# A change to a kernel

A Trainium2 kernel in Tile. Each change is traced through the code before it is run; then its result is given, and at the end why.

## The inputs

From the reference program:

~~~python
kernel_name = 'mk_xattn_seq_d2_seqx_r2_b4c051'
~~~

The reference program's inputs, by name, type and shape:

~~~text
x: float32 [4, 1024, 512]
ctx_1024: float32 [4, 64, 512]
L0_xattn_Wq_s: float32 [16, 512, 32]
L0_xattn_bq_s: float32 [16, 32]
L0_xattn_Wk_s: float32 [16, 512, 32]
L0_xattn_bk_s: float32 [16, 32]
L0_xattn_Wv_s: float32 [16, 512, 32]
L0_xattn_bv_s: float32 [16, 32]
L0_xattn_W1: float32 [512, 512]
L0_xattn_b1: float32 [512]
L0_xattn_g1: float32 [512]
L0_xattn_be1: float32 [512]
L0_xattn_Wq_c: float32 [16, 512, 32]
L0_xattn_bq_c: float32 [16, 32]
L0_xattn_Wk_c: float32 [16, 512, 32]
L0_xattn_bk_c: float32 [16, 32]
L0_xattn_Wv_c: float32 [16, 512, 32]
L0_xattn_bv_c: float32 [16, 32]
L0_xattn_W2: float32 [512, 512]
L0_xattn_b2: float32 [512]
L0_xattn_g2: float32 [512]
L0_xattn_be2: float32 [512]
L0_xattn_g3: float32 [512]
L0_xattn_be3: float32 [512]
L0_xattn_Wf1: float32 [512, 2048]
L0_xattn_bf1: float32 [2048]
L0_xattn_Wf2: float32 [2048, 512]
L0_xattn_bf2: float32 [512]
L1_xattn_Wt: float32 [512, 512]
L1_xattn_bt: float32 [512]
L1_xattn_Wv: float32 [512, 512]
L1_xattn_bv: float32 [512]
L1_xattn_Wg: float32 [512, 1024]
L1_xattn_bg: float32 [512]
L1_xattn_gamma: float32 [512]
L1_xattn_beta: float32 [512]
~~~

## The kernel

This version passes the check below. Parts that the changes do not touch are left out, as marked.

~~~python
import math
from contextlib import ExitStack
import concourse.bass as bass
import concourse.tile as tile
from concourse import mybir
from concourse._compat import with_exitstack
from concourse.masks import make_identity
F32 = mybir.dt.float32
FR = mybir.dt.float32r
AF = mybir.ActivationFunctionType
ALU = mybir.AluOpType
AX = mybir.AxisListType
PSUM = bass.MemoryType.PSUM
DRAM = bass.MemoryType.DRAM
P = 128
B, T, C, H = 4, 1024, 512, 16
DH = C // H
S = 64
FF = 4 * C
NC = C // P
NF = FF // P
TG = 512
NJ = TG // P
NG = T // TG
NT = T // P
HG = P // DH
EPS = 1e-5
QSCALE = math.sqrt(DH)
# ... lines 29 to 31 left out
Z = {'eb0': ['st', 's', 'st'], 'eb1': ['s', 'st'], 'tn': 0, 'alf': 30, 'spf': 2, 'vo': 0, 'ring': 5, 'rq': 'scalar', 'pf': 30, 'gt': 0, 'ge': ['vector', 'scalar', 'gpsimd'], 'gw': 1, 'chain': [(0, 0), (0, 1)], 'wst': 1, 'p4f': 0.75, 'sp0': 1, 'a0': 1.5, 'dv1': [1, 3, 5, 7], 'sn': 0, 'stay2': 4, 'jm': 2, 'banks': ['tp', 'tp', 'mm', 'mm'], 'tail': 'g0 S g1 D t4 t5 g2 t6 t7 g3 g4 g5 g6 g7', 'za': [0, 0, 0, 0, 0, 0, 0, 1], 'ba': [0, 0, 0, 0, 0, 1, 1, 1], 'hp': 500, 'grp': 2, 'grp0': 0, 'lag': 1, 's': 4, 'f': 0, 'st': 3, 'av': 1, 'tpm': 's', 'den': 'st', 'main': 1.0, 'ahead0': 1.5, 'ahead1': 1.5, 'phi0': 10, 'phi1': 10, 'dv': [], 'mp': 2, 'ahead_l': 1.5, 'spread': 1, 'amg': 1, 'amt': 1, 'sa1': 1, 'w2l': 0, 'a2k': 16, 'a2': 5, 'a2s': 4, 'xp': 12, 'late': [0.38, 0.25, 0.12, 0.25], 'tpl': 6, 'fill': 1.0, 'so0': 10, 'so1': 20, 'so2': 0, 'den_at': 0, 'o3': [0, 3, 1, 2], 'o9': [0, 7, 1, 6, 2, 5, 4, 3], 'o5': [0, 5, 1, 4, 2, 3], 'o7': [0, 7, 2, 1, 3, 6, 4, 5], 'val': {(0, 1): (1, 0), (1, 1): (0, 1), (2, 0): (1, 1)}, 'lat': [0.2, 1.0, 0], 'pt': 7, 'per': 1, 'den_add': 'p', 'dve': 1}
COLS = ["bq_s", "bk_s", "bv_s", "g1", "be1", "g2", "be2", "bq_c", "bk_c", "g3", "be3", "bt", "bv1", "bf1"]
COL_AT = {name: NC * i for i, name in enumerate(COLS)}
NCOLS = NC * (len(COLS) - 1) + NF
ROWS = ["b1", "b2", "bv_c", "bf2", "gamma", "beta", "bg", "bv1"]
def raw(ap):
    return ap.bitcast(F32)
@with_exitstack
def decoder_then_fusion(ctx: ExitStack, tc: tile.TileContext, x, ctxT, cols, rows,
# ... lines 41 to 53 left out
    def split(hi, lo, src, uid, lo_eng=None):
        latest["hi"] = nc.scalar.copy(hi, src).ins
        (lo_eng or nc.vector).tensor_tensor(lo, src, hi, ALU.subtract)
    def split_biased(hi, lo, src, bias):
        nc.scalar.activation(hi, src, AF.Identity, bias=bias)
        nc.vector.scalar_tensor_tensor(lo, src, bias, hi, ALU.add, ALU.subtract)
    def load_split(pool, stage, w, name, sign=1.0, eng=None, tag="stage", width=C):
        k, n = w.shape[0] // P, w.shape[1]
        hi = pool.tile([P, k, n], FR, tag=f"{name}_hi", name=f"{name}_hi")
        lo = pool.tile([P, k, n], FR, tag=f"{name}_lo", name=f"{name}_lo")
        for c in range(k):
            for m in range(0, n, C):
                st = stage.tile([P, width], F32, tag=tag, name=f"st_{name}_{c}_{m}")[:, :C]
                (eng or nc.sync).dma_start(st, chunks(w)[:, c, m : m + C])
                at = slice(m, m + C)
                nc.scalar.activation(hi[:, c, at], st, AF.Copy, scale=sign)
                if sign == 1.0:
                    nc.vector.tensor_tensor(lo[:, c, at], st, hi[:, c, at], ALU.subtract)
                else:
                    nc.vector.scalar_tensor_tensor(lo[:, c, at], st, sign, hi[:, c, at],
                                                   ALU.mult, ALU.subtract)
        return hi, lo
    def products(ps, a, b, n_terms, a_at, b_at, begun=False):
        last = n_terms - 1
        for c in range(n_terms):
            for k, (i, j) in enumerate(((0, 0), (0, 1), (1, 0))):
                nc.tensor.matmul(ps, a_at(a[i], c), b_at(b[j], c), start=not begun and c == 0 and k == 0,
                                 stop=c == last and k == 2)
    def product_steps(psum_of, a, b, a_at, b_at, width, end):
        held = {}
        def step(c):
            if c == 0:
                held["ps"] = psum_of()
            for k, (i, j) in enumerate(((0, 0), (0, 1), (1, 0))):
                nc.tensor.matmul(held["ps"], a_at(a()[i], c), b_at(b()[j], c),
                                 start=c == 0 and k == 0, stop=c == NC - 1 and k == 2)
            if c == NC - 1:
                end(held["ps"])
        per = Z["per"]
        def steps(c):
            for i in range(c, c + per):
                step(i)
        return [(3 * width * per, lambda c=c: steps(c)) for c in range(0, NC, per)]
    def run(*streams, speed=None, sooner=None):
        speed = [v for v, s in zip(speed or [1.0] * len(streams), streams) if s]
        sooner = [v for v, s in zip(sooner or [0] * len(streams), streams) if s]
        streams = [s for s in streams if s]
        left = [sum(t for t, _ in s) or 1 for s in streams]
        total, at = list(left), [0] * len(streams)
        while any(i < len(s) for i, s in zip(at, streams)):
            k = min((k for k in range(len(streams)) if at[k] < len(streams[k])),
                    key=lambda k: (1 - left[k] / total[k]) / speed[k])
            t, f = streams[k][at[k]]
            if sooner[k]:
                with tc.high_priority(offset=sooner[k]):
                    f()
            else:
                f()
            left[k] -= t
            at[k] += 1
    def behind(*engines):
        stack = ExitStack()
        for eng in engines:
            last = next(i for i in reversed(nc.cur_bb.bb.instructions) if i.engine == eng.engine)
            stack.enter_context(tc.issue_after(last))
        return stack
    ident = const.tile([P, P], F32, tag="ident", name="ident")
    make_identity(nc, ident)
    ident_r = const.tile([P, P], FR, tag="ident_r", name="ident_r")
# ... lines 123 to 128 left out
    for i, name in enumerate(("bq_s", "bq_c")):
        nc.vector.tensor_scalar(nbq[:, i * NC : (i + 1) * NC],
                                colv[:, COL_AT[name] : COL_AT[name] + NC], -1.0, None, ALU.mult)
    def col(name, c):
        at = COL_AT[name] + c
        return colv[:, at : at + 1]
    latest = {}
    def moments(src, uid):
        stats = small.tile([P, nc.vector.BN_STATS_DIM], F32, tag="stats", name=f"stats_{uid}")
        nc.vector.bn_stats(stats, src)
# ... lines 139 to 142 left out
        latest["rstd"] = nc.gpsimd.tensor_tensor(rstd, rstd, neg_half, ALU.pow).ins
        return mv[:, 0:1], rstd
    def normalise(dst, src, uid):
        mean, rstd = moments(src, uid)
        nc.vector.tensor_scalar(dst, src, mean, rstd, ALU.subtract, ALU.mult)
    groups = [(b, n) for b in range(B) for n in range(NG)]
    def dram_tiles(name, keys, shape):
# ... lines 150 to 156 stand in the diff
    inv_dram = dram_tiles("invd", groups, [H, TG])
    tiles_all = [(b, i) for b in range(B) for i in range(NT)]
    x2_dram = dram_tiles("x2", tiles_all, [P, C])
    x3_dram = dram_tiles("x3", tiles_all, [P, C])
    wm_dram = dram.tile([P, 2, NC, C], F32, tag="wm_d", name="wm_d")
    side_dram = dram.tile([3, B, C], F32, tag="side_d", name="side_d")
    gate_bias_dram = dram.tile([1, C], F32, tag="gb_d", name="gb_d")
# ... lines 164 to 166 left out
    class Stream:
# ... lines 168 to 170 left out
        def fill(self):
            while len(self.tiles) < min(len(self.sources), self.used + self.slots):
                src = self.sources[len(self.tiles)]
                t = self.pool.tile([P, C], F32, tag="chunk", name=f"chunk_{len(self.tiles)}", bufs=self.slots)
                t = t[:, : src.shape[-1]]
                getattr(nc, Z["rq"]).dma_start(t, src)
# ... lines 177 to 182 left out
    def setup_sources():
# ... lines 184 to 186 left out
        side = every(chunks(WvT), wgv, wt)
        main = every(ct, chunks(Wk_c), chunks(Wv_c))
        return [w[:, c] for c in range(NC) for w in (wt, wgt)] + every(ct) + (side + main if Z["vo"] else main + side)
    def setup(psum, rows_pool, stream):
        held = {}
# ... lines 192 to 195 left out
        def halve(pool, name, tag, c):
            if c == 0:
                held[name] = [pool.tile([P, NC, C], FR, tag=f"{tag}{k}", name=f"{name}{k}") for k in range(2)]
            hi, lo = held[name]
            stream.take(lambda src: split(hi[:, c], lo[:, c], src, f"{name}_{c}"))
        def halve_small(name, src):
            shape = [P, NC, src.shape[-1]]
            parts = [rows_pool.tile(shape, FR, tag=f"{name}{k}", name=f"{name}{k}") for k in range(2)]
            nc.vector.tensor_copy(parts[0], src)
            nc.vector.tensor_tensor(parts[1], src, parts[0], ALU.subtract)
            held[name] = parts
        def put(ps, m, bias, dst, uid):
            out_row = rows_pool.tile([P, C], F32, tag="side", name=f"side_{uid}", bufs=2)
            if bias is None:
                nc.vector.tensor_copy(out_row[:m], ps[:m])
            else:
                nc.vector.tensor_tensor(out_row[:m], ps[:m], held[bias][:m], ALU.add)
            held[f"row_{uid}"] = out_row
            nc.sync.dma_start(dst, out_row[:m])
        def across(a, m, w, bias, dst, uid):
            return product_steps(lambda: psum(f"psp_{uid}")[:m], lambda: held[a], lambda: held[w],
                                 lambda t, c: t[:, c, :], lambda t, c: t[:, c, :], C,
                                 lambda ps: put(ps, m, bias, dst, uid))
        def across_raw(a, m, bias, dst, uid):
            def step(c):
                if c == 0:
                    held["ps"] = psum(f"psp_{uid}")[:m]
                stream.take(lambda w: nc.tensor.matmul(held["ps"], held[a][:, c, :], w, start=c == 0, stop=c == NC - 1))
                if c == NC - 1:
                    put(held["ps"], m, bias, dst, uid)
            return [(4 * C, lambda c=c: step(c)) for c in range(NC)]
        def matrix(pool):
            def loads():
# ... lines 229 to 235 left out
            def pool_context(c):
                stream.take(lambda src: nc.vector.tensor_reduce(
                    held["pooled"][:, c], src.rearrange("p (b s) -> p b s", s=S), AX.X, ALU.add))
                if c == NC - 1:
                    nc.vector.tensor_scalar(held["pooled"], held["pooled"], 1.0 / S, None, ALU.mult)
            def merged(ps, o):
                parts = [rows_pool.tile([P, C], FR, tag=f"wm{k}", name=f"wm{k}_{o}") for k in range(2)]
                split(parts[0], parts[1], ps, f"wm_{o}")
                for k in range(2):
                    nc.sync.dma_start(wm_dram[:, k, o], raw(parts[k]))
            steps = [(0, lambda c=c, name=name: halve(pool, name, name, c)) for c in range(NC) for name in ("wt", "wgt")]
            steps += [(0, loads)] + [(0, lambda c=c: pool_context(c)) for c in range(NC)]
# ... lines 248 to 252 left out
        def context(pool):
            def load_context(c):
                if c == 0:
                    held["kcT"] = pool.tile([P, NC, B * S], F32, tag="kcT", name="kcT_a")
                    held["ct"] = [pool.tile([P, NC, B * S], FR, tag=f"ct{k}", name=f"ct{k}") for k in range(2)]
                hi, lo = held["ct"]
                stream.take(lambda src: split(hi[:, c], lo[:, c], src, f"ct_{c}"))
            def keys(ps, g):
                nc.vector.tensor_scalar(held["kcT"][:, g], ps, col("bk_c", g), None, ALU.add)
# ... lines 262 to 277 left out
        def vision():
            def turn():
# ... lines 280 to 286 left out
            def constant():
                ps = psum("pag0")
                for c in range(NC):
                    nc.tensor.matmul(ps[:1, :B], col("bt", c), held["vpT"][:, c, :], start=c == 0,
# ... lines 291 to 294 left out
            steps = across_raw("pooled", B, "bv1", side_dram[0], "v") + [(16, turn)]
# ... lines 296 to 298 left out
    def self_attention(ph):
        QST, KST = 3, 4
        STACK_ORDER = ["qs2", "ks0", "ks1", "qs0", "qs1", "ks2", "ks3"]
        stacks = {}
        for w in STACK_ORDER:
            stk = ph.enter_context(tc.tile_pool(name=f"stk_{w}", reuse_waits="tile", bufs=1))
            stacks[w] = stk.tile([P, HG, TG], FR, tag=w, name=w)
# ... lines 306 to 319 left out
        xp = fronts_of.enter_context(tc.tile_pool(name="xp_a", reuse_waits="tile", bufs=4))
        xnp = fronts_of.enter_context(tc.tile_pool(name="xn_a", reuse_waits="tile", bufs=1))
        qkp = fronts_of.enter_context(tc.tile_pool(name="qk_a", reuse_waits="tile", bufs=2))
        early_banks, psum_count = list(Z["eb0"]), []
        def psum(name):
            kind = early_banks[len(psum_count) % len(early_banks)]
            psum_count.append(name)
# ... lines 327 to 335 left out
        ones = cst.tile([P, DH], F32, tag="ones", name="ones")
        nc.gpsimd.memset(ones, 1.0)
        KS, KM = 3 * DH, 3 * DH + 2
        q_stacks = [stacks[f"qs{i}"] for i in range(QST)]
        k_stacks = [stacks[f"ks{i}"] for i in range(KST)]
        def ones_rows():
            with tc.issue_after(latest["rstd"]):
                for t in k_stacks:
                    nc.gpsimd.memset(raw(t[KS:KM]), 1.0)
        AHEAD = 4
        LATENCY = Z["lat"]
        xn = {}
        def front(b, n):
            uid = f"s{b}_{n}"
            hs = []
            def load(j):
                i = n * NJ + j
                t = xp.tile([P, C], F32, tag="x", name=f"x_{b}_{i}")
                nc.sync.dma_start(t, x[b, i * P : (i + 1) * P, :])
                normalise(t, t, f"{uid}_{j}")
                hs.append(t)
            def turn(c):
                if c == 0:
                    xn[b, n] = [xnp.tile([P, NC, TG], FR, tag=f"xn{n}_{k}", name=f"xn{k}_{uid}") for k in range(2)]
                parts = xn[b, n]
                tp = psum(f"tpn_{uid}_{c}")
                for j, t in enumerate(hs):
                    nc.tensor.transpose(tp[:, j * P : (j + 1) * P], t[:, c * P : (c + 1) * P], ident)
                with tc.issue_after(latest["hi"]) if c and (b, n) in Z["chain"] else ExitStack():
                    nc.scalar.activation(tp, tp, AF.Identity, bias=col("be1", c), scale=col("g1", c))
                split(parts[0][:, c, :], parts[1][:, c, :], tp, f"{uid}_{c}")
            return [(0, lambda j=j: load(j)) for j in range(NJ)], [(TG, lambda c=c: turn(c)) for c in range(NC)]
# ... lines 368 to 374 left out
        def columns(tiles, n):
            at = [j for j, tile in enumerate(tiles) if tile // NJ == n]
            if not at:
                return None
            first = tiles[at[0]] % NJ
            return slice(at[0] * P, (at[-1] + 1) * P), slice(first * P, (first + len(at)) * P)
        sources = {"k": (Wk_s, 1.0), "q": (Wq_s, -1.0), "v": (Wv_s, 1.0)}
        slices = {}
        def weight_slice(which, i, w):
            t = wp.tile([P, 2, NC, w], FR, tag=f"w{w}", name=f"w{which}_{i}", bufs=None if w == P else 1)
            if (which, i) in slices:
                nc.sync.dma_start(raw(t), slices[which, i])
                return t
            src, sign = sources[which]
# ... lines 389 to 393 left out
            nc.sync.dma_start(st, chunks(src)[:, :, i * w : (i + 1) * w])
            nc.scalar.activation(t[:, 0], st, AF.Copy, scale=sign)
            nc.vector.scalar_tensor_tensor(t[:, 1], st, sign, t[:, 0], ALU.mult, ALU.subtract)
            slices[which, i] = dram.tile([P, 2, NC, w], F32, tag=f"w{which}{i}", name=f"w{which}{i}")
            nc.sync.dma_start(slices[which, i], raw(t))
            return t
        ws = {}
        def values(b, n, half):
# ... lines 402 to 409 left out
            for j in range(NJ):
                steps += product_steps(
                    lambda j=j: psum(f"pv_{b}_{n}_{half}_{j}")[:, : C // 2],
                    lambda: xn[b, n], lambda: [ws["v"][:, 0], ws["v"][:, 1]],
# ... lines 414 to 416 left out
        def project(b, n, g):
            steps = []
            for which, to in (("k", k_dram), ("q", q_dram)):
# ... lines 420 to 422 left out
                def end(ps, which=which, to=to):
                    parts = [qkp.tile([P, TG], FR, tag=f"part{k}", name=f"{which}{k}_{b}_{n}_{g}")
                             for k in range(2)]
                    bias = col("bk_s", g) if which == "k" else nbq[:, g : g + 1]
                    split_biased(parts[0], parts[1], ps, bias)
                    moves = [(to[b, n, g], slice(0, TG), slice(0, TG))] if which == "k" else [
                        (to[b, h, g], *shared) for h, tiles in enumerate(tiles_of(b, g))
# ... lines 430 to 437 stand in the diff
                    lambda which=which: [ws[which, g][:, 0], ws[which, g][:, 1]], lambda: xn[b, n],
                    lambda a, c: a[:, c, :], lambda a, c: a[:, c, :], TG, end)
            return steps
        units = [(b, g, h, tiles) for b in range(B) for g in range(NC) for h, tiles in enumerate(tiles_of(b, g))]
        order = list(range(KST))
        k_at, k_held, q_at, v_at, v_held = {}, [None] * KST, {}, {}, set()
# ... lines 444 to 449 stand in the diff
            for m, key in enumerate(keys_of(u)):
                if key in k_held:
                    slot = k_held.index(key)
# ... lines 453 to 462 stand in the diff
            if (b, g) not in v_at:
                v_at[b, g] = vp.tile([P, NT, P], F32, tag="v", name=f"v_{b}_{g}")
            new = [key[2] for key in keys_of(u) if key not in v_held]
            v_held.update(keys_of(u))
            if new:
# ... lines 468 to 476 stand in the diff
            def begin():
                held["top"] = small.tile([P, HG, NJ, NG], F32, tag="top", name=f"top_{u}", bufs=2)
                held["least"] = small.tile([P, HG, NJ], F32, tag="least", name=f"least_{u}", bufs=2)
            def width(tile, m):
                return min(TG, (tile + 1) * P - m * TG)
            def scores(r, j, m):
                w = width(tiles[j], m)
                sc = ps_s.tile([P, TG], F32, tag="s", name=f"s_{u}_{r}_{j}_{m}")
                nc.tensor.matmul(sc[:, :w], q_at[u][:KS, r, j * P : (j + 1) * P],
                                 k_at[u, m][:KS, r, :w], start=True, stop=True)
                far = tiles[j] >= NJ
                dst = held["top"][:, r, j, m : m + 1] if far else held["least"][:, r, j : j + 1]
                if m == tiles[j] // NJ:
                    nc.vector.tensor_tensor_reduce(sc[:, :w], sc[:, :w], mask[:, TG - w :],
                                                   1.0, TOP, ALU.add, ALU.min, dst)
                else:
                    nc.vector.tensor_reduce(dst, sc, AX.X, ALU.min)
            steps = [(0, begin)]
            for r in range(HG):
# ... lines 496 to 499 left out
        def put_maxima(u, top, least):
            tiles, qs = units[u][3], q_at[u]
            far = [j for j, tile in enumerate(tiles) if tile >= NJ]
            if far:
                nc.vector.tensor_reduce(least[:, :, far[0] :], top[:, :, far[0] :], AX.X, ALU.min)
            rows = HG * NJ
            tp = ps_of[Z["tpm"]][0].tile([rows, P], F32, tag=ps_of[Z["tpm"]][1], name=f"tpm_{u}")
            nc.tensor.transpose(tp, least.rearrange("p r j -> p (r j)"), ident)
            mT = [small.tile([rows, P], FR, tag=f"mT{k}", name=f"mT{k}_{u}", bufs=1) for k in range(2)]
            nc.vector.tensor_scalar(mT[0], tp, -1.0, None, ALU.mult)
            nc.vector.scalar_tensor_tensor(mT[1], tp, -1.0, mT[0], ALU.mult, ALU.subtract)
            for k in range(2):
                nc.scalar.dma_start(raw(qs[KS + k : KS + k + 1].rearrange("p r (j q) -> p (r j) q", q=P)),
                                    raw(mT[k]))
        def attend(u):
# ... lines 515 to 519 left out
            def exps(kb, r, m):
# ... lines 521 to 527 left out
                for i in range(m):
                    nc.tensor.matmul(st[:, i], k_at[u, kb // NJ][:KM, r + i, (kb % NJ) * P : (kb % NJ + 1) * P],
                                     q_at[u][:KM, r + i, c0:], start=True, stop=True)
                for i in range(0, m, 2):
                    k = min(m, 2)
                    at = (r + i) % 2
                    nc.scalar.activation(held[kb][(r + i) // 2][:, at : at + k, c0:], st[:, i : i + k], AF.Exp,
                                         scale=-QSCALE)
                done = r + m
                for i in range(HG // 2):
# ... lines 538 to 544 left out
            def weigh_all(kbs):
                if kbs[0] == order[0]:
                    held["av"] = ps_av.tile([P, TG], F32, tag="av", name=f"av_{u}")
                    todo = [(kb, r) for kb in kbs for r in range(HG)[::-1]]
                else:
                    todo = [(kb, r) for kb in kbs[::-1] for r in range(HG)[::-1]]
                if kbs[-1] == last:
                    todo = [(kb, r) for kb in sorted(kbs, key=lambda k: k == last) for r in range(HG)[::-1]]
                def one(kb, r):
                    c0 = first_col[kb]
                    return nc.tensor.matmul(held["av"][r * DH : (r + 1) * DH, c0:],
                                            v_at[b, g][:, kb, r * DH : (r + 1) * DH],
                                            held[kb][r // 2][:, r % 2, c0:], start=kb == order[0], stop=kb == last)
                if Z["hp"]:
                    lead = todo[0]
                    first = one(*lead).ins
                    with tc.issue_after(first), tc.high_priority(offset=Z["hp"]):
                        for at in todo[1:]:
                            one(*at)
                else:
                    for at in todo:
                        one(*at)
                for kb in kbs:
                    weigh(kb)
            def weigh(kb):
                c0 = first_col[kb]
                if kb != order[0]:
                    spare = u + Z["spf"] - len(units)
                    for i, (t, p) in enumerate(zip(held[0], held[kb])):
# ... lines 574 to 581 left out
            def sums():
                den = ps_of[Z["den"]][0].tile([P, TG], F32, tag=ps_of[Z["den"]][1], name=f"den_{u}")
                for r in range(HG)[::-1]:
                    nc.tensor.matmul(den[r * DH : (r + 1) * DH, :], ones, held[0][r // 2][:, r % 2, :],
# ... lines 586 to 588 left out
                for n in range(NG):
                    if shared := columns(tiles, n):
                        nc.sync.dma_start(den_dram[b, n][g * HG : (g + 1) * HG, shared[1]], dens[::DH, shared[0]])
# ... lines 592 to 594 left out
            due = {sum(len(a) for a in groups_of[: i + 1]) - 1 + Z["lag"]: a for i, a in enumerate(groups_of)}
            steps = []
            for i in range(len(order) + Z["lag"]):
                if i < len(order):
# ... lines 599 to 601 left out
                    steps += [(m * w, lambda kb=kb, r=r, m=m: exps(kb, r, m)) for r in range(0, HG, m)]
                if i in due:
                    kbs = due[i]
                    steps.append((4 * sum(TG - first_col[kb] for kb in kbs), lambda kbs=kbs: weigh_all(kbs)))
            return steps, [(5 * TG, sums)]
        pieces = []
        fronts = {at: front(*at) for at in groups}
        for b, g, n in [(b, g, n) for b in range(B) for g in range(NC) for n in range(NG)]:
# ... lines 610 to 623 left out
            pieces.append(piece)
        def loads(u, since):
            return [(0, lambda: load_stacks(u, since))]
        run(pieces[0])
        early_banks[:] = Z["eb1"]
        load_stacks(0, 0)
        run(maxima(0), pieces[1] + loads(1, 0), speed=(Z["sp0"], 1))
        k = int(len(pieces[AHEAD]) * Z["p4f"])
        pieces[AHEAD + 1] = pieces[AHEAD][k:] + pieces[AHEAD + 1]
        pieces[AHEAD] = pieces[2] + pieces[3] + loads(2, 0) + pieces[AHEAD][:k]
        early_banks[:] = ["s"]
        current = []
        def switch(name):
            def step():
                while current:
                    current.pop().__exit__(None, None, None)
                if name:
                    current.append(tc.tile_pool(name=name, bufs=1, reuse_waits="tile"))
                    step.pool = current[-1].__enter__()
            step.tile = lambda *a, **kw: step.pool.tile(*a, **kw)
            return step
        def late_steps():
            rows_pool = ph.enter_context(tc.tile_pool(name="rows_a", bufs=1, reuse_waits="tile"))
            matrix, context, vision = setup(psum, rows_pool, stream)
            steps = []
            parts = list(zip(("matrix", "context", None), (matrix, context, vision), LATENCY))
            for name, part, wait in [parts[i] for i in ((0, 2, 1) if Z["vo"] else (0, 1, 2))]:
# ... lines 651 to 664 left out
        begun = []
        before, first_late = [], len(units) - AHEAD
        for u in range(len(units)):
# ... lines 668 to 671 left out
            ahead, begun = begun, []
            if not ahead and u + 1 < len(units):
                ahead = maxima(u + 1)
            if u and u + 2 < len(units) and Z["phi%d" % n]:
                begun = maxima(u + 2)
                k = Z["phi%d" % n]
                first = begun[: k]
                first.insert(Z["tpl"], ahead.pop())
                ahead, begun = ahead + first, begun[k:]
# ... lines 681 to 695 left out
    def cross_attention(ph):
        def pool(name, bufs=1, **kw):
            return ph.enter_context(tc.tile_pool(name=f"{name}_x", bufs=bufs, reuse_waits="tile", **kw))
        w1p, rowp, hp, wqp, xnp, wts = pool("w1"), pool("row"), pool("hp", 4), pool("wq"), pool("xn"), pool("wts")
# ... lines 700 to 710 left out
        def parts_of(name, uid, bufs=1):
# ... lines 712 to 715 left out
        def self_parts(b, n):
            uid = f"x{b}_{n}"
            flat = "h (a t) -> (h a) t"
# ... lines 719 to 724 left out
            def divide(g):
                inv = avp.tile([P, TG], F32, tag="inv", name=f"inv_{uid}_{g}")
                src = inv_dram[b, n].rearrange("(g r) t -> g r t", r=HG)
# ... lines 728 to 736 left out
        def self_end(b, n):
# ... lines 738 to 752 left out
            def turn(c):
# ... lines 754 to 756 left out
                xn = held["xn"]
# ... lines 758 to 765 left out
            loads = [(0, lambda j=j: load(j)) for j in range(NJ)]
# ... lines 767 to 772 left out
            turns = [(TG, lambda c=c: turn(c)) for c in range(NC)]
# ... lines 774 to 780 left out
        def cross(b, n):
# ... lines 782 to 785 left out
            def spread_keys():
                for r in range(HG):
                    at = slice(r * DH, (r + 1) * DH)
                    block = [t[at, :, r * S : (r + 1) * S] for t in keys]
                    nc.vector.tensor_copy(block[0], kcT[at, :, b, :])
                    nc.vector.tensor_tensor(block[1], kcT[at, :, b, :], block[0], ALU.subtract)
            def scores(j, half):
                uid = f"c{b}_{n * NJ + j}_{half}"
                sc = ps_sc.tile([P, HH, S], F32, tag="sc", name=f"sc_{uid}")
                flat = sc.rearrange("p h s -> p (h s)")
                for k in range(2):
                    g = half * 2 + k
                    products(flat[:, k * HG * S : (k + 1) * HG * S], qT, keys, 1,
# ... lines 799 to 803 left out
                if half:
                    nc.vector.tensor_scalar(top, top, QSCALE, None, ALU.mult)
                    for h in range(HH):
                        nc.scalar.activation(pr[:, h], sc[:, h], AF.Exp, scale=-QSCALE,
                                             bias=top[:, h : h + 1], accum_out=den[:, h : h + 1])
                else:
                    nc.vector.tensor_tensor(pr, sc, top.unsqueeze(2).to_broadcast([P, HH, S]), ALU.subtract)
# ... lines 811 to 816 left out
            def turn(j, half):
# ... lines 818 to 825 left out
            def weigh(j, half):
# ... lines 827 to 830 left out
                for k in range(4)[::-1]:
                    m = half * 4 + k
                    r = (m % 2) * 2 * DH
                    nc.tensor.matmul(av[r : r + 2 * DH, (m // 2) * P : (m // 2 + 1) * P],
                                     vbd[:, b, m, :], pT[:, k, :], start=True, stop=True)
                if half:
                    ca = [ptp.tile([P, NC, P], FR, tag=f"ca{k}", name=f"ca{k}_{uid}", bufs=2)
                          for k in range(2)]
                    flat = [t.rearrange("p c q -> p (c q)") for t in ca]
                    split(flat[0], flat[1], av, uid)
# ... lines 841 to 852 left out
            for k in range(len(halves) + 5):
                if k < len(halves):
                    steps.append((3 * C, lambda at=halves[k]: scores(*at)))
                if 0 <= k - 2 < len(halves):
                    steps.append((2 * C, lambda at=halves[k - 2]: turn(*at)))
                if 0 <= k - 3 < len(halves):
                    steps.append((2 * C, lambda at=halves[k - 3]: weigh(*at)))
# ... lines 860 to 862 left out
        ends = [self_end(*at) for at in groups] + [([], [], [], [])] * 3
        run(ends[0][0] + ends[0][1])
        wqc = load_split(wqp, xp, Wq_c, "wqc", sign=-1.0, eng=nc.scalar, tag="x")
        if Z["a2"] >= 3:
            run(ends[1][0])
        kcT = wts.tile([P, NC, B, S], F32, tag="kcT", name="kcT")
        nc.sync.dma_start(kcT.rearrange("p c b s -> p (c b s)"), kc_dram)
        kbd = [[wts.tile([P, NC, HG * S], FR, tag=f"kbd{k}_{i}", name=f"kbd{k}_{i}") for k in range(2)]
               for i in range(2)]
        for pair in kbd:
            for t in pair:
                nc.gpsimd.memset(raw(t), 0.0)
        vbd = wts.tile([P, B, H // 2, 2 * DH], F32, tag="vbd", name="vbd")
        nc.gpsimd.memset(vbd, 0.0)
        for b in range(B):
            for k in range(2):
                src = vc_dram[b * S : (b + 1) * S, :].rearrange("s (n r d) -> s n r d", r=2, d=DH)
                nc.sync.dma_start(vbd[k * S : (k + 1) * S, b, :, k * DH : (k + 1) * DH], src[:, :, k, :])
        gate = ExitStack()
        k = Z["a2k"]
        run(ends[1][1][:k])
        if Z["a2"] == 5:
            run(ends[1][1][k:], ends[0][2])
            if Z["gt"] == 1:
                gate = behind(*(getattr(nc, e) for e in Z["ge"]))
            run(ends[0][3])
        else:
            run(ends[0][2] + ends[0][3], ends[1][1][k:])
        if Z["gt"] == 2:
            gate = behind(*(getattr(nc, e) for e in Z["ge"]))
        w2 = []
        def load_w2():
            w2.extend(load_split(wts, xp, W2, "w2", eng=nc.scalar, tag="x"))
        if Z["gw"]:
            with gate:
                load_w2()
                run(ends[2][0])
            run(ends[1][2])
        else:
            load_w2()
            with gate:
                run(ends[2][0])
            run(ends[1][2])
        for k, at in enumerate(groups):
            later = list(ends[k + 1][3]) + ends[k + 2][2]
            for i, step in enumerate(ends[k + 3][0]):
                later.insert(2 * i, step)
            steps = cross(*at)
            if k == 0 and Z["w2l"]:
                steps.insert(Z["w2l"], (0, load_w2))
            run(steps, ends[k + 2][1] + later, speed=(1.5,1.0))
    coupling = [const.tile([P, NT], F32, tag=f"coupling_{b}", name=f"coupling_{b}") for b in range(B)]
    gate_dram = dram_tiles("gd", tiles_all, [P, C])
    def feed_forward(ph):
        def pool(name, bufs=1, **kw):
            return ph.enter_context(tc.tile_pool(name=f"{name}_f", bufs=bufs, reuse_waits="tile", **kw))
        xp, xnp, gz, t512 = pool("xp", 4), pool("xn"), pool("gz", 4), pool("t512", 2)
# ... lines 920 to 931 left out
        kept_pools = {(w, f): pool(f"wf{w}_{f}") for f in range(NF) for w in (1, 2) if f < STAY[w]}
        wp = pool("w", 2)
        kept, slices = {}, {}
        def weight(which, f):
# ... lines 936 to 938 left out
            t = (kept_pools[which, f] if stay else wp).tile([P, 2, C], FR, tag=f"wf{which}", name=f"wf{which}_{f}")
            if (which, f) in slices:
                nc.sync.dma_start(raw(t), slices[which, f])
# ... lines 942 to 947 left out
            else:
                eng.dma_start(st, Wf2[f * P : (f + 1) * P, :])
            split(t[:, 0], t[:, 1], st, f"wf{which}_{f}")
            if stay:
                kept[which, f] = t
            else:
# ... lines 954 to 959 stand in the diff
            def load(j):
                t = xp.tile([P, C], F32, tag="x", name=f"h_{uid}_{j}")
                nc.sync.dma_start(t, x2_dram[b, n * NJ + j])
                normalise(t, t, f"{uid}_{j}")
# ... lines 964 to 971 stand in the diff
                    nc.tensor.transpose(tp[:, j * P : (j + 1) * P], t[:, c * P : (c + 1) * P], ident)
                nc.scalar.activation(tp, tp, AF.Identity, bias=col("be3", c), scale=col("g3", c))
                split(xn[0][:, c, :], xn[1][:, c, :], tp, f"{uid}_{c}")
            return ([(C, lambda j=j: load(j)) for j in range(NJ)],
                    [(TG, lambda c=c: turn(c)) for c in range(NC)], held)
        ys, early = {}, []
        def at_end(b):
# ... lines 979 to 985 stand in the diff
                if n == 0:
                    rows_at["agree"] = t512.tile([P, C], F32, tag="agree", name=f"agree_{b}", bufs=1)
                    nc.sync.dma_start(rows_at["agree"], side_dram[2, b : b + 1, :].to_broadcast([P, C]))
                for j in range(NJ):
                    y = xp.tile([P, C], F32, tag="y", name=f"y_{uid}_{j}", bufs=5)
                    nc.sync.dma_start(y, x2_dram[b, n * NJ + j])
# ... lines 992 to 1002 stand in the diff
                    w[1, f] = weight(1, f).rearrange("p k (c h) -> p k c h", c=NC)
                    w[2, f] = weight(2, f)
                return [(0, load)] + product_steps(
                    lambda: bank("mm", f"ph_{uid}_{f}"),
                    lambda: [w[1, f][:, 0], w[1, f][:, 1]], lambda: xn["xn"],
                    lambda w, c: w[:, c, :], lambda t, c: t[:, c, :], TG, lambda ps: hidden(ps, f))
            def second(f):
                def step(j):
                    if f == 0:
                        acc.append(ps_acc.tile([P, C], F32, tag="acc", name=f"acc_{uid}_{j}"))
                    last = f == NF - 1
                    with tc.issue_after(done[-1]) if done else ExitStack():
                        for m, (i0, i1) in enumerate(((0, 0), (0, 1), (1, 0))):
                            mm = nc.tensor.matmul(acc[j], held[f][i0][:, j * P : (j + 1) * P], w[2, f][:, i1],
                                                  start=f == 0 and m == 0, stop=last and m == 2)
                    if last:
                        if Z["jm"] and (b, n) == groups[-1]:
                            done.append(mm.ins)
                        end(j)
                return [(3 * C, lambda j=j: step(j)) for j in range(NJ)]
            def end(j):
                i = n * NJ + j
                y = ys[b, i]
# ... lines 1026 to 1045 stand in the diff
            for c in range(NC):
                nc.tensor.transpose(tp[:, c * P : (c + 1) * P], ys[b, i][:, c * P : (c + 1) * P], ident)
            split(*xT, tp.rearrange("p (c q) -> p c q", c=NC), uid)
        def gates(b, n):
            steps = []
            for j in range(NJ):
                i, held = n * NJ + j, {}
                uid = f"o{b}_{i}"
                def turn(i=i, held=held, uid=uid):
                    held["xT"] = [t2.tile([P, NC, P], FR, tag=f"xT{k}", name=f"xT{k}_{uid}", bufs=2)
                                  for k in range(2)]
                    turned(b, i, held["xT"])
                def end(ps, i=i, uid=uid):
                    gp = t2.tile([P, C], F32, tag="gp", name=f"gp_{uid}")
                    nc.vector.tensor_tensor(gp, ps, rows_at["gb"], ALU.add)
                    nc.sync.dma_start(gate_dram[b, i], gp)
                steps += [(2 * C, turn)] + product_steps(
# ... lines 1063 to 1065 left out
        def routing(b):
# ... lines 1067 to 1079 left out
            nc.scalar.activation(rw, cp, AF.Exp, bias=top, accum_out=den)
# ... lines 1081 to 1086 left out
            for k, name in enumerate(("vision", "vgate")):
                rows_at[name] = t2.tile([P, C], F32, tag=name, name=f"{name}_{b}")
# ... lines 1089 to 1095 left out
        def fuse(b, i, gate, g, z, z_eng=None, at_once=False, sooner=0):
# ... lines 1097 to 1104 left out
            nc.vector.scalar_tensor_tensor(g, g, mean, rows_at["gamma"], ALU.subtract, ALU.mult)
# ... lines 1106 to 1110 left out
            nc.sync.dma_start(out[b, i * P : (i + 1) * P, :], g)
        def finish():
            b = B - 1
            zs = []
            for i in range(NT - NJ):
                z = gz.tile([P, C], F32, tag="z", name=f"z_o{b}_{i}")
                nc.sync.dma_start(z, x3_dram[b, i])
# ... lines 1118 to 1124 stand in the diff
            def gate(i):
                kind = ["acc"] * NJ + Z["banks"]
                ps = ps_acc.tile([P, C], F32, tag="acc", name=f"pg_o{b}_{i}") if i < NJ else bank(kind[i], f"pg_o{b}_{i}")
                nc.tensor.matmul(ps, rows_at["ones_r"], rows_at["gb_r"], start=True, stop=False)
                products(ps, xTs[i], rows_at["wm"], NC, lambda t, c: t[:, c, :], lambda w, c: w[:, c, :], begun=True)
                gs[i] = ps
            behind = ExitStack()
            for item in Z["tail"].split():
                if item in "SD":
                    behind.close()
                    behind.enter_context(tc.issue_after(spread if item == "S" else summed))
                elif item[0] == "g":
                    gate(int(item[1]))
                else:
                    i = int(item[1])
                    turned(b, i, xTs[i])
            behind.close()
            for i in range(NT):
                g = (gz if i % 2 else xp).tile([P, C], F32, tag="g" if i % 2 else "x", name=f"g_o{b}_{i}")
                fuse(b, i, gs[i], g, zs[i], nc.vector if Z["za"][i] else nc.gpsimd, Z["ba"][i], Z["sn"])
        t2 = pool("t2")
# ... lines 1146 to 1154 stand in the diff
                nc.sync.dma_start(raw(rows_at["wm"][k]), wm_dram[:, k])
            rows_at["gamma"], rows_at["beta"] = load_row(t2, "gamma"), load_row(t2, "beta")
            rows_at["a0"] = t2.tile([P, B], F32, tag="a0", name="a0")
# ... lines 1158 to 1165 stand in the diff
            low = t2.tile([1, C], FR, tag="gbl", name="gbl")
            nc.vector.tensor_copy(gb[:1], rows_at["gb"][:1])
            nc.vector.tensor_tensor(low, rows_at["gb"][:1], gb[:1], ALU.subtract)
            nc.sync.dma_start(raw(gb[1:]), raw(low))
            rows_at["ones"] = t2.tile([P, P], F32, tag="ones", name="ones_g")
            nc.gpsimd.memset(rows_at["ones"], 1.0)
        constants()
        fused = []
        for k in range(1, len(groups) + 1):
# ... lines 1175 to 1182 stand in the diff
            if k == len(groups):
# ... lines 1184 to 1192 stand in the diff
_OUT = (B, T, C)
def kernel(**inputs):
    import numpy as np
    import concourse.bacc as bacc
    from concourse.bass_utils import run_bass_kernel_spmd as run
    a = {k: np.asarray(v) for k, v in inputs.items()}
# ... lines 1199 to 1204 left out
    arrays = {
# ... lines 1206 to 1208 left out
        "rows": np.stack([by_row[k].reshape(C) for k in ROWS]),
# ... lines 1210 to 1217 left out
    args = [nc.dram_tensor(k, v.shape, mybir.dt.from_np(v.dtype), kind="ExternalInput").ap()
            for k, v in arrays.items()]
    args.append(nc.dram_tensor("out_0", _OUT, F32, kind="ExternalOutput").ap())
    with tile.TileContext(nc, schedule_with_timeline_sim=True) as tc:
        decoder_then_fusion(tc, *args)
    r = run(nc, [arrays], core_ids=[0])
    return r.results[0]["out_0"]
~~~

## The check

Each version is built for the chip and then run in the instruction-level simulator with its race detector on. The run must end, and the outputs must be finite and agree with the reference within bounds. A version can fail by a data race, a semaphore race, a deadlock, NaN or inf, wrong values, a read of memory that it has not written, or a refusal by the build. The simulator fills memory that was never written with NaN and refuses most reads of bytes that still belong to an earlier tile. Tile gives a tile its slot at its first write; tiles of one tag take their slots in the order in which the code first writes them, while other ready work may be reordered; a deadlock over slots is found when the kernel is built.

## Change 1, to the kernel above

~~~diff
--- before.py
+++ after.py
@@ -150,7 +150,7 @@
         return {k: dram.tile(shape, F32, tag=f"{name}_{'_'.join(map(str, k))}",
                              name=f"{name}_{'_'.join(map(str, k))}") for k in keys}
     q_dram, k_dram = (dram_tiles(f"{w}d", [(b, n, g) for b, n in groups for g in range(NC)],
-                                 [2 * DH, HG * TG]) for w in "qk")
+                                 [2, P, TG]) for w in "qk")
     v_dram = dram_tiles("vd", [(b,) for b in range(B)], [P, NT, C])
     av_dram = dram_tiles("avd", [(b, n, g) for b, n in groups for g in range(NC)], [P, TG])
     den_dram = dram_tiles("dend", groups, [H, TG])
@@ -430,8 +430,7 @@
                         if (shared := columns(tiles, n))]
                     for dram_tile, at, src in moves:
                         for k in range(2):
-                            dst = dram_tile[k * DH : (k + 1) * DH].rearrange("d (r t) -> r d t", t=TG)
-                            nc.sync.dma_start(dst[:, :, at], raw(parts[k])[:, src])
+                            nc.sync.dma_start(dram_tile[k][:, at], raw(parts[k])[:, src])
                 steps.append((0, load))
                 steps += product_steps(
                     lambda which=which: psum(f"p{which}_{b}_{n}_{g}"),
@@ -444,6 +443,9 @@
         def keys_of(u):
             b, g, _, tiles = units[u]
             return [(b, g, m) for m in range(tiles[-1] // NJ + 1)]
+        def pile(stack, src, parts):
+            for i, k in enumerate(parts):
+                nc.sync.dma_start(raw(stack)[i * DH : (i + 1) * DH], src[k].rearrange("(r d) t -> d r t", d=DH))
         def load_stacks(u, since):
             b, g, h, _ = units[u]
             used = {k for w in range(since, u + 1) for k in keys_of(w)}
@@ -453,10 +455,7 @@
                 else:
                     slot = next(i for i in order if k_held[i] not in used)
                     k_held[slot] = key
-                    stack, src = raw(k_stacks[slot]), k_dram[b, m, g]
-                    flat = stack.rearrange("p r t -> p (r t)")
-                    nc.sync.dma_start(flat[DH : 3 * DH], src)
-                    nc.sync.dma_start(flat[:DH], src[:DH])
+                    pile(k_stacks[slot], k_dram[b, m, g], (0, 0, 1))
                 order.remove(slot)
                 order.append(slot)
                 k_at[u, m] = k_stacks[slot]
@@ -468,9 +467,7 @@
                 kbs = slice(new[0] * NJ, (new[-1] + 1) * NJ)
                 nc.sync.dma_start(v_at[b, g][:, kbs], v_dram[b,][:, kbs, g * P : (g + 1) * P])
             q_at[u] = q_stacks[u % len(q_stacks)]
-            flat = raw(q_at[u]).rearrange("p r t -> p (r t)")
-            nc.sync.dma_start(flat[: 2 * DH], q_dram[b, h, g])
-            nc.sync.dma_start(flat[2 * DH : 3 * DH], q_dram[b, h, g][:DH])
+            pile(q_at[u], q_dram[b, h, g], (0, 1, 0))
         def maxima(u):
             tiles = units[u][3]
             held = {}
@@ -954,6 +951,9 @@
                 slices[which, f] = dram.tile([P, 2, C], F32, tag=f"wf{which}d{f}", name=f"wf{which}d{f}")
                 nc.sync.dma_start(slices[which, f], raw(t))
             return t
+        def input_parts(n, name):
+            pool, tag = ((xnp, "xn"), (t2, "late"))[n]
+            return [pool.tile([P, NC, TG], FR, tag=f"{tag}{k}", name=f"{name}{k}") for k in range(2)]
         def front(b, n):
             uid = f"f{b}_{n}"
             hs, held = [], {}
@@ -964,8 +964,7 @@
                 hs.append(t)
             def turn(c):
                 if c == 0:
-                    held["xn"] = [xnp.tile([P, NC, TG], FR, tag=f"xn{k}", name=f"xn{k}_{uid}")
-                                  for k in range(2)]
+                    held["xn"] = input_parts(n, f"xn_{uid}_")
                 xn = held["xn"]
                 tp = psum_tp(f"tpn_{uid}_{c}")
                 for j, t in enumerate(hs):
@@ -979,7 +978,7 @@
             return b == B - 1
         def kept_tiles(b):
             return range(NT - NJ, NT) if at_end(b) else ()
-        def feed(b, n, xn, turns):
+        def feed(b, n, xn):
             uid = f"f{b}_{n}"
             held, w, acc, done = {}, {}, [], []
             def begin():
@@ -992,11 +991,9 @@
                     nc.gpsimd.tensor_tensor(y, y, bf2, ALU.add)
                     ys[b, n * NJ + j] = y
             def hidden(ps, f):
-                h = t512.tile([P, TG], F32, tag="hT", name=f"hT_{uid}_{f}")
-                nc.scalar.activation(h, ps, AF.Relu, bias=col("bf1", f))
+                nc.scalar.activation(ps, ps, AF.Relu, bias=col("bf1", f))
                 parts = [t512.tile([P, TG], FR, tag=f"hs{i}", name=f"hs{i}_{uid}_{f}") for i in range(2)]
-                nc.vector.tensor_copy(parts[0], h)
-                nc.vector.tensor_tensor(parts[1], h, parts[0], ALU.subtract)
+                split(parts[0], parts[1], ps, f"h_{uid}_{f}")
                 held[f] = parts
             def first(f):
                 def load():
@@ -1026,20 +1023,26 @@
                 nc.vector.tensor_tensor(y, acc[j], y, ALU.add)
                 if i not in kept_tiles(b):
                     nc.sync.dma_start(x3_dram[b, i], y)
-                junk = t512.tile([P, C], F32, tag="hT", name=f"junk_{uid}_{j}")
+                junk = t512.tile([P, C], F32, tag="junk", name=f"junk_{uid}_{j}")
                 nc.vector.tensor_tensor_reduce(junk, y, rows_at["agree"], 1.0, 0.0, ALU.mult, ALU.add,
                                                coupling[b][:, i : i + 1])
-            steps = [(0, begin)]
-            together = NF - (Z["jm"] if (b, n) == groups[-1] else 0)
-            for f in range(NF + 1):
-                if f < NF:
-                    steps += first(f)
-                if f == NF + Z["tn"]:
-                    steps += turns
-                if 0 < f <= together:
-                    steps += second(f - 1)
-            late = [second(f) for f in range(together, NF)]
-            return steps + [step for j in range(NJ) for step in [l[j] for l in late]]
+            def others(turns, ahead):
+                steps = [(0, begin)]
+                together = NF - (Z["jm"] if (b, n) == groups[-1] else 0)
+                turn_at = dict(zip(range(NF - NC - 1, NF - 1), turns))
+                def in_turn(step):
+                    with behind(nc.tensor):
+                        step()
+                for f in range(1, NF + 1):
+                    steps += first(f) if f < NF else ahead
+                    if f in turn_at:
+                        t, turn = turn_at[f]
+                        steps.append((t, lambda turn=turn: in_turn(turn)))
+                    if f <= together:
+                        steps += second(f - 1)
+                late = [second(f) for f in range(together, NF)]
+                return steps + [step for j in range(NJ) for step in [l[j] for l in late]]
+            return first(0), others
         def turned(b, i, xT):
             uid = f"o{b}_{i}"
             tp = bank("mm" if i in kept_tiles(b) else "tp", f"tp_{uid}")
@@ -1118,7 +1121,7 @@
                 zs.append(z)
             zs += [ys[b, i] for i in range(NT - NJ, NT)]
             spread, summed = routing(b)
-            late = [xnp.tile([P, NC, TG], FR, tag=f"xn{k}", name=f"xTl{k}") for k in range(2)]
+            late = input_parts(1, "xTl")
             at = [slice(j * P, (j + 1) * P) for j in range(NJ)]
             xTs = [[t[:, :, s] for t in early] for s in at] + [[t[:, :, s] for t in late] for s in at]
             gs = {}
@@ -1146,9 +1149,11 @@
         bf2 = load_row(t2, "bf2")
         loads, turns, xn = front(*groups[0])
         run(loads + turns)
-        loads, turns, xn_next = front(*groups[1])
-        run(feed(*groups[0], xn, turns), loads)
-        xn = xn_next
+        begun, others = feed(*groups[0], xn)
+        loads, turns, xn = front(*groups[1])
+        ahead, others_next = feed(*groups[1], xn)
+        run(begun + others(turns, ahead), loads)
+        others = others_next
         def constants():
             rows_at["wm"] = [t2.tile([P, NC, C], FR, tag=f"wm{k}", name=f"wm{k}") for k in range(2)]
             for k in range(2):
@@ -1158,8 +1163,6 @@
             nc.sync.dma_start(rows_at["a0"], agree0_dram.to_broadcast([P, B]))
             rows_at["gb"] = t2.tile([P, C], F32, tag="gb", name="gb")
             nc.sync.dma_start(rows_at["gb"], gate_bias_dram.to_broadcast([P, C]))
-            for k in range(2):
-                early.append(t2.tile([P, NC, TG], FR, tag=f"early{k}", name=f"early{k}"))
             rows_at["ones_r"] = t2.tile([2, P], FR, tag="ones_r", name="ones_r")
             nc.gpsimd.memset(raw(rows_at["ones_r"]), 1.0)
             gb = rows_at["gb_r"] = t2.tile([2, C], FR, tag="gbr", name="gbr")
@@ -1175,8 +1178,9 @@
             b, n = groups[k - 1]
             side = gates(b, n)
             if k == len(groups) - 1:
-                side = [(2 * C, lambda i=i: turned(b, i, [t[:, :, i * P : (i + 1) * P] for t in early]))
-                        for i in range(NJ)]
+                side = [(0, lambda: early.extend(input_parts(0, "xTe")))]
+                side += [(2 * C, lambda i=i: turned(b, i, [t[:, :, i * P : (i + 1) * P] for t in early]))
+                         for i in range(NJ)]
             if n == NG - 1 and k < len(groups):
                 side.append((C, lambda b=b: routing(b)))
                 fused = [(2 * C, lambda b=b, i=i: fuse(b, i, *fetch(b, i))) for i in range(NT)]
@@ -1184,9 +1188,12 @@
                 finish()
                 break
             held_over, now, fused = ([], fused[:3], fused[3:]) if n == NG - 1 else (fused, [], [])
-            loads, turns, xn_next = front(*groups[k + 1]) if k + 1 < len(groups) else ([], [], None)
-            run(feed(*groups[k], xn, turns), held_over + loads + side + now, speed=(1.0, 1.3))
-            xn = xn_next
+            loads, turns, ahead, others_next = [], [], [], None
+            if k + 1 < len(groups):
+                loads, turns, xn = front(*groups[k + 1])
+                ahead, others_next = feed(*groups[k + 1], xn)
+            run(others(turns, ahead), held_over + loads + side + now, speed=(1.0, 1.3))
+            others = others_next
     for phase in (self_attention, cross_attention, feed_forward):
         with ExitStack() as ph:
             phase(ph)
~~~

### Trace

1. The hunks, in order.
 - `q_dram`/`k_dram` tiles go from `[2 * DH, HG * TG]` = [64, 2048] to `[2, P, TG]` = [2, 128, 512].
 - The `project` stores become `dram_tile[k][:, at]` from `raw(parts[k])[:, src]`.
 - New `pile` writes three 32-partition bands of a stack; `load_stacks` uses it for k with (0, 0, 1) and for q with (0, 1, 0).
 - New `input_parts` gives group n=0 tags `xn0/1` in `xnp`, and n=1 tags `late0/1` in `t2`.
 - `front.turn` takes its tiles from it.
 - `feed` loses `turns` and returns `first(0), others`.
 - `hidden` runs Relu in place in PSUM and calls `split`; tag `hT` is gone and `junk` is added in `t512`.
 - `others` puts the four turns at f in `range(NF - NC - 1, NF - 1)`, each inside `behind(nc.tensor)`, and appends `ahead` at f = NF.
 - `finish` takes `late` from `input_parts(1, ...)`; `early` moves from `t2` to `input_parts(0, "xTe")`.
 - The first run and the main loop chain `others` from group to group.

2. DRAM layout. Is a row of the stacks now another value? Partition p of `parts[k]` is r*32+d. `src[k].rearrange("(r d) t -> d r t", d=DH)` has shape [32, 4, 512], like `raw(stack)[i*32:(i+1)*32]`. The old k loads put src rows 0:64 (hi, lo) at partitions 32:96 and hi at 0:32, which is hi, hi, lo = (0, 0, 1). The old q loads gave hi, lo, hi = (0, 1, 0). Both agree. Rows 96:98 are not touched, since i ends at 2. The stack's partition dimension stays dim 0, which the Trainium skill's DMA page requires on the SBUF side, and the (r, d) regrouping is on the DRAM side. This closes.

3. Space. `early0/1` took 2 × 4 × 512 × 4 = 16384 bytes of `t2` and `late0/1` take the same. `hT` was 2 × 2048 bytes and `junk` is 2 × 2048. The sum does not move.

4. `hidden`. Relu reads and writes fp32 `ps` on ScalarE, then ScalarE copies to hi, then VectorE subtracts hi (SBUF) from `ps` (PSUM). VectorE has one PSUM input, and the Trainium skill's PSUM page allows one. The PSUM write is 4 bytes wide. Legal.

5. Reuse of `xn` and `late`. Group k+1's parts share a slot with group k-1. The last reader of k-1 is `first(15)`, emitted in its own `others`, before group k's. `xTe` is first written at k = 7, after group 6 finished reading `xn`; `xTl` comes in `finish`, after group 7. The order of slots closes.

6. `hs` and the weights taken from `wp`, 2 slots each. At f=16 `ahead` writes hs of the next f=0 into the slot of f=14, whose reader `second(14)` was emitted at f=15. `second(15)` follows. For the last group `together` = 14, and `first(15)` takes the slot of 13, read at f=14. No cycle is seen.

7. `behind(nc.tensor)`. In `in_turn` the name resolves to the outer function; `behind = ExitStack()` is local to `finish`. It adds an edge from a matmul already traced to later transposes, so it points forward. How `nc.cur_bb` looks under Tile is not printed; nothing rests on it.

8. The turns now come earlier. `turn(c)` loops `for j, t in enumerate(hs)`, and `hs` grows only by `hs.append(t)` in `load(j)`. Are all four loads traced before the first turn? `run` decides, by least `(1 - left/total)/speed`.

9. Main loop first. With n=1 in `groups[k-1]` the loads stand first in the second stream. With n=0 (k=3, 5) they follow five fuse steps: 5 × 1024 + 2048 = 7168, against a total of 7168 + 28672 = 35840 (the gates taken as 1024 + 6144 each), so 0.2. The second stream has speed 1.3, and the first turn stands near 0.65 of the first stream. The loads come well before it. At k=1 there is no `held_over`, so they are earlier still.

10. First run: `run(begun + others(turns, ahead), loads)`, both speeds 1.0. Stream 1 is four loads of C = 512, total 2048, so progress after them is 0.25, 0.5, 0.75, 1. Stream 0: each `first` is 4 × 3 × 512 = 6144 (`per` = 1), each `second` is 4 × 3 × 512 = 6144.
 - begun: 6144.
 - first(1..15): 92160; `ahead`: 6144.
 - second(0..15): 98304, as `together` is 16 for group 0.
 - turns: 4 × 512 = 2048.
 - total: 204800.

11. First trips: at 0 against 0, `min` takes stream 0; after its first matmul step load 0 runs (0.25). Load 1 waits for stream 0 to pass 0.25, load 2 for 0.5, load 3 for 0.75.

12. `turn_at` has keys 11, 12, 13, 14. Work before turn 0: 6144 + 10 × 12288 (f=1..10) + 6144 (first(11)) = 135168, so 0.66. Load 3 has not run, because stream 1 stands at 0.75. Turn 1 comes after 135168 + 512 + 6144 + 6144 = 147968, so 0.7225, still below 0.75. Turn 2 comes after 160768, so 0.785, with load 3 done. So turns 0 and 1 of group (0, 1) see three entries in `hs`.

13. Effect. For c = 0 and 1 the transposes write `tp` columns 0:384. The next line, `nc.scalar.activation(tp, tp, AF.Identity, bias=col("be3", c), scale=col("g3", c))`, reads all of `tp`, and `split` stores it into all of `xn[0][:, c, :]`. Columns 384:512 of this `tp` tile are written by no instruction before that read. Nothing adds the missing transposes when load 3 arrives later. The old code set the turns at f = 16, at about 0.97, where four loads had run, so the loop was safe there.

14. Could reordering save it? No: the fourth transpose is never traced, so no schedule holds it. The bank's bytes are those of an earlier `tp` tile or were never written; the check refuses such a read.

15. Ranking: the only certain fault is the short `hs` in the first run, present on every schedule. The forecast is a read of PSUM columns that the tile never wrote, with NaN or wrong values as the less likely form of the same fault.

Verdict before the run: it reads memory that it has not written, or goes out of bounds (chance of passing: 4 in 100).

### Result

The version read memory that it had not written, or went out of bounds.

~~~text
RuntimeError: Attempt to read data for psum tensor tpn_f0_1_0_16692 (id: 1957) accessed memory that's potentially conflicting with
  - tpn_f0_0_2_16154 (line 924, id: 1939)
~~~

## Trying a fix

Steps 10 to 13 found this fault: `tpn_f0_1_0` is turn 0 of group (0, 1), read with columns 384:512 unwritten and still belonging to `tpn_f0_0_2`. The first `run` must trace load 3 before turn 0; its missing `speed` is the place.

~~~diff
--- before.py
+++ after.py
@@ -1153,5 +1153,5 @@
         loads, turns, xn = front(*groups[1])
         ahead, others_next = feed(*groups[1], xn)
-        run(begun + others(turns, ahead), loads)
+        run(begun + others(turns, ahead), loads, speed=(1.0, 1.3))
         others = others_next
         def constants():
~~~

Load 3 now waits for 0.75/1.3 = 0.577 of the first stream, and turn 0 stands at 0.66, so every turn sees four entries in `hs`. The main loop already keeps this order. The four `x` slots were last read by group (0, 0)'s turns, traced before this run, and no tile is added. What remains is a fault in the later groups or in `finish` that this stop hid. Chance of passing: 82 in 100.

The patched version passed the check.

The patched version passed the check; it was not run on a chip. The patch cures the fault: all four loads are traced before the turns, so no transpose is missing. It gives up only some spreading of the loads along the first stream, as load 3 now falls just past 0.577. The order still rests on a ratio of speeds. That no other tile takes an `x` slot of `xp` during this run rests on left-out lines, among them those where `weight` makes its `st`. No run tested the change's other hunks alone, so none is proven by itself.

## Why change 1 failed

The rule is in the code: `for j, t in enumerate(hs)` sees only what earlier traced loads appended. In the passing kernel, `if f == NF + Z["tn"]` put the turns after 190464 of 198656, with all loads traced. A run on a chip would go wrong too (not run): the transposes of the fourth `hs` tile for `c` = 0 and 1 were never traced, so values made from stale PSUM would enter those two chunks of `xn` for the last 128 rows of group (0, 1).

The trace in hindsight. The forecast was right. Step 12 decided it, with step 13 supplying the unwritten columns. Step 13's "at about 0.97" fits the end of the old turns, 192512 / 198656 = 0.969; the first of them came at 0.959, and its conclusion stands. Step 9 assumed the 6144 of each gate's products, whose width stands in left-out lines; the patched version passed with that loop unchanged. Step 7 left `nc.cur_bb` open; the patched version passing with the same `behind(nc.tensor)` settles it as harmless to the check. Step 14 left open whether the bytes were stale or unwritten; the message shows an earlier tile's.

To carry over. When steps, totals or speeds change in streams merged by progress, recompute at what fraction each dependent step falls, and compare it, with the speeds counted, with the fraction at which the other stream has traced everything that step iterates over.
